# A change to a kernel

A Trainium2 kernel in raw Bass. Each change is traced through the code before it is run; then its result is given, and at the end why.

## The inputs

From the reference program:

~~~python
kernel_name = 'mk_conv_attn_hybrid_d2_conv_nhwc256_r2_813df9'
~~~

The reference program's inputs, by name, type and shape:

~~~text
x: float32 [2, 32, 32, 128]
L0_conv_qkv_w: float32 [128, 384]
L0_conv_qkv_b: float32 [384]
L0_conv_rpb: float32 [8, 13, 13]
L0_conv_proj_w: float32 [128, 128]
L0_conv_proj_b: float32 [128]
L0_conv_g1_w: float32 [128, 32]
L0_conv_g1_b: float32 [32]
L0_conv_g2_w: float32 [32, 1]
L0_conv_g2_b: float32 [1]
L0_conv_ln_g: float32 [128]
L0_conv_ln_b: float32 [128]
L1_attn_Wt: float32 [128, 32]
L1_attn_Wx: float32 [128, 32]
L1_attn_bh: float32 [32]
L1_attn_Wa: float32 [32, 1]
L1_attn_ba: float32 [1]
L1_ffn_gate_w: float32 [128, 8]
L1_ffn_gate_b: float32 [8]
L1_ffn_w1: float32 [8, 128, 512]
L1_ffn_b1: float32 [8, 512]
L1_ffn_w2: float32 [8, 512, 128]
L1_ffn_b2: float32 [8, 128]
~~~

## The kernel

This version passes the check below. Parts that the changes do not touch are left out, as marked.

~~~python
from contextlib import ExitStack
import numpy as np
import concourse.bass as bass
from concourse import mybir
F32 = mybir.dt.float32
I32 = mybir.dt.int32
U32 = mybir.dt.uint32
ALU = mybir.AluOpType
ACT = mybir.ActivationFunctionType
AX = mybir.AxisListType.X
P = 128
B, HT, WD, C = 2, 32, 32, 128
NT = B * HT * WD
L = HT * WD
ROWS = P // WD
NB = NT // P
# ... lines 17 to 19 left out
NH, HD = 8, 16
HP = 32
# ... lines 22 to 24 left out
KEYS = tuple(rows * WD for rows in KEY_ROWS)
# ... lines 26 to 33 left out
U = 32
DEPTH = 4
GH = C // 4
QPG = P // U
CH = 8
NE, FF = 8, 512
FC = FF // P
CAP = -(-5 * NT // (4 * NE))
TILES = NE * CAP // P
# ... lines 43 to 53 stand in the diff
         ("proj", 2 * C), ("sel", NG),
         ("lng", C), ("lnb", C), ("wt", U), ("wx4", P), ("wa", 2 * U), ("gate", NE), ("gateb", NE),
         ("b1", NE * FC), ("bh", 1), ("ba", 1), ("tri", P), ("first", NE), ("limit", NE), ("ids", NB)]
CST, _n = {}, 0
# ... lines 58 to 64 left out
def first_key(j):
    return (0, (ROWS * (j % BPI) - HALO) * WD, L - KEYS[BOTTOM])[kind_of(j)]
def value_block(j, c):
    return (c, 4 + j % BPI - 1 + c, 2 + c)[kind_of(j)]
def value_tokens(n):
    img, k = divmod(n, VB)
    return img * L + ((0, P, L - 2 * P, L - P)[k] if k < 4 else WD + (k - 4) * P)
# ... lines 72 to 81 left out
class Chain:
    def __init__(self, eng, sem):
        self.eng, self.sem, self.n = eng, sem, 0
    def __call__(self, instruction):
        self.n += 1
        instruction.then_inc(self.sem, 1)
        self.eng.wait_ge(self.sem, self.n)
    def end(self):
        self.eng.sem_clear(self.sem)
# ... lines 91 to 166 left out
def query_block(t, phase):
    return next((p for p in range(NB) if phase_step(p, phase) == t), None)
# ... lines 169 to 176 left out
    return n + sum(phase_step(p, 5) < t for p in range(NB))
def sixth_reads(t):
    n = sum(values_step(2 * j + 1) < t for j in range(BS, NB))
    return n + sum(phase_step(p, 5) < t for p in range(NB))
# ... lines 181 to 187 stand in the diff
        def sem(name):
            return ctx.enter_context(nc.semaphore(name))
        cst = sb("cst", [P, CST_COLS])
        def c_(name, lo=0, hi=None):
            a, b = CST[name]
            return cst[:, a + lo:(a + hi if hi is not None else b)]
# ... lines 194 to 198 left out
        front = sb("front", [P, DEPTH * QPG * L])
        conv = sb("conv", [P, 3 * L + VB * NH * HP])
        q_par = [conv[:, r * L:(r + 1) * L] for r in range(2)]
        kT = conv[:, 2 * L:3 * L]
        vals = conv[:, 3 * L:3 * L + VB * NH * HP].rearrange("p (n h d) -> p n h d", n=VB, h=NH)
        ring = [front[:, i * QPG * L:(i + 1) * QPG * L] for i in range(DEPTH)]
        o = 0
        xe = front[:, o:o + TILES * C].rearrange("p (n c) -> p n c", n=TILES)
        o += TILES * C
        xr = front[:, o:o + TILES * (REC - C)].rearrange("p (n c) -> p n c", n=TILES)
        o += TILES * (REC - C)
        xeT = front[:, o:o + NE * CAP]
        o += NE * CAP
        h = [front[:, o + i * FC * CAP:o + (i + 1) * FC * CAP].rearrange("p (c k) -> p c k", c=FC) for i in range(3)]
# ... lines 213 to 222 stand in the diff
            btab.append(back[:, o:o + NH * k].rearrange("p (h k) -> p h k", h=NH))
            o += NH * k
        btab.append(btab[TOP])
        prob = [back[:, o + i * NG * PW:o + (i + 1) * NG * PW].rearrange("p (g k) -> p g k", g=NG)
                for i in range(3)]
        o += 3 * NG * PW
        pts = [back[:, o + i * NG * PW:o + (i + 1) * NG * PW].rearrange("p (c k) -> p c k", c=PW // P)
               for i in range(2)]
        size = o + 2 * NG * PW
        w1 = back[:, 0:NE * FF].rearrange("p (e f) -> p e f", e=NE)
        w2 = back[:, NE * FF:2 * NE * FF].rearrange("p (e c d) -> p e c d", e=NE, c=FC)
# ... lines 234 to 239 stand in the diff
        mn = [sb(f"mn{i}", [P, NG]) for i in range(3)]
        rzx = [sb(f"rzx{i}", [P, NH * HP]) for i in range(2)]
        sbq = sb("sbq", [P, 2])
        hg2b = sb("hg2b", [P, 1])
        gt = sb("gt", [P, NB])
        k4 = sb("k4", [P, NT])
        q4 = sb("q4", [P, B * L // QPG])
        pm = sb("pm", [P, L])
        g1 = pm[:, 0:L // 2]
# ... lines 249 to 254 left out
        rec = [sb(f"rec{i}", [P, REC]) for i in range(2)]
        xnT = sb("xnT", [P, P])
# ... lines 257 to 262 left out
        mv = sb("mv", [P, 2])
        sv = sb("sv", [P, 1])
        sy = sb("sy", [P, 1])
        sw = sb("sw", [P, 1])
        mx = sb("mx", [P, 1])
# ... lines 268 to 272 left out
        slot = sb("slot", [P, 1])
        slots = [sb(f"slots{i}", [P, 1], U32) for i in range(2)]
        lge = sb("lge", [P, TILES, NE])
        zg = sb("zg", [P, TILES])
        prb = sb("prb", [P, TILES])
        dest = sb("dest", [P, TILES], U32)
        ps = ctx.enter_context(nc.psum_tensor("ps", [P, 8 * 512], F32))
        def bank(i, lo=0, hi=512):
            return ps[:, 512 * i + lo:512 * i + hi]
        ld_cst, ld_rest, ld_x, ld_w = sem("ld_cst"), sem("ld_rest"), sem("ld_x"), sem("ld_w")
        ld_xT = [sem(f"ld_xT{i}") for i in range(4)]
        ld_edge, ld_inner = sem("ld_edge"), sem("ld_inner")
        ones_ready = sem("ones_ready")
        small_ready, pads_ready = sem("small_ready"), sem("pads_ready")
        q_done, k_done, v_done, g1_done = sem("q_done"), sem("k_done"), sem("v_done"), sem("g1_done")
        q_ready, k_ready, v_ready, g1_ready = sem("q_ready"), sem("k_ready"), sem("v_ready"), sem("g1_ready")
        gz_done, gt_ready = sem("gz_done"), sem("gt_ready")
        s_done, n_ready, p_ready, pt_done = sem("s_done"), sem("n_ready"), sem("p_ready"), sem("pt_done")
        ptd_ready, pta_ready, pv_done = sem("ptd_ready"), sem("pta_ready"), sem("pv_done")
        ots_ready, z_done, rz_ready, zt_done = sem("ots_ready"), sem("z_done"), sem("rz_ready"), sem("zt_done")
        otn_ready, proj_done, y_ready = sem("otn_ready"), sem("proj_done"), sem("y_ready")
        pair_done = sem("pair_done")
        turn_done, turn_copied = sem("turn_done"), sem("turn_copied")
        sixth_done, sixth_read = sem("sixth_done"), sem("sixth_read")
        misc_done, misc_read, scratch_read = sem("misc_done"), sem("misc_read"), sem("scratch_read")
        ln_scale, ln_rows, ln_last = sem("ln_scale"), sem("ln_rows"), sem("ln_last")
        t_ready = [sem(f"t_ready{i}") for i in range(4)]
        tT_done, tT_ready = sem("tT_done"), sem("tT_ready")
        k4_done, k4_ready, q4_done, q4_ready = sem("k4_done"), sem("k4_ready"), sem("q4_done"), sem("q4_ready")
        pool_sums, dve_sums, h_ready, h_used = sem("pool_sums"), sem("dve_sums"), sem("h_ready"), sem("h_used")
        least_ready, pm_ready = sem("least_ready"), sem("pm_ready")
        sy_ready, xn_ready, oh_ready, slot_ready = sem("sy_ready"), sem("xn_ready"), sem("oh_ready"), sem("slot_ready")
        last_turned, last_copied = sem("last_turned"), sem("last_copied")
# ... lines 306 to 312 stand in the diff
        ge_ready, prb_ready, b2w_ready, dest_ready = sem("ge_ready"), sem("prb_ready"), sem("b2w_ready"), sem("dest_ready")
        out_st = sem("out_st")
        dve_chain, pool_chain = sem("dve_chain"), sem("pool_chain")
        END = T + 14
# ... lines 317 to 330 left out
        def keys_whole(u):
            return GROUPS[GROUP_AT[u]].half is None
        KEYS_NEEDED = {BIASED[0] + 1: 1, BIASED[1] + 1: 2, T // 2: 4}
        def pool_part(u, n):
            g = GROUPS[GROUP_AT[u]]
            if g.half is not None:
                return (0, HL) if n < 6 else (0, 0)
            if u in HEAVY:
                return (0, L) if n < 2 else (0, HL)
            if g.block < BPI:
                return (0, L) if n < 2 else (0, HL)
            return (0, L) if n < 2 else (0, HL) if n == 2 else (0, 0)
        def slot_bank(k):
            if k >= TILES - 2:
                return bank(k - TILES + 6, 0, P)
# ... lines 346 to 349 left out
        def _(sp):
            sp.dma_start(cst[:, 0:CST_FIRST], cst_d[:, 0:CST_FIRST]).then_inc(ld_cst, 16)
            for i in range(2):
                sp.dma_start(xT[:, i * 512:(i + 1) * 512], xT_d[:, i * 512:(i + 1) * 512]).then_inc(ld_xT[i], 16)
            sp.dma_start(btab[TOP].rearrange("p h k -> p (h k)"), top_d).then_inc(ld_edge, 16)
            for i in range(2, 4):
                sp.dma_start(xT[:, i * 512:(i + 1) * 512], xT_d[:, i * 512:(i + 1) * 512]).then_inc(ld_xT[i], 16)
            sp.dma_start(btab[INNER].rearrange("p h k -> p (h k)"), inner_d).then_inc(ld_inner, 16)
            sp.dma_start(cst[:, CST_FIRST:CST_COLS], cst_d[:, CST_FIRST:CST_COLS]).then_inc(ld_rest, 16)
            sp.dma_start(x_all[:, :, :], x_d.rearrange("(n p) c -> p n c", p=P)).then_inc(ld_x, 16)
            sp.wait_ge(blank_ready, 1)
            sp.dma_start(xbuf_d.rearrange("(n p) c -> p n c", p=P),
                         rec[0][:, None, :].broadcast_to([P, TILES, REC])).then_inc(blank_st, 16)
            for past, table in ((2, bottom_d), (RPI, top_d), (RPI + 2, bottom_d)):
                sp.wait_ge(n_ready, NG * past)
                sp.dma_start(btab[TOP].rearrange("p h k -> p (h k)"), table).then_inc(ld_edge, 16)
            def store(i):
                sp.wait_ge(sixth_read, sixth_reads(phase_step(i, 5) + 1))
                sp.dma_start(out_d[i * P:(i + 1) * P, :], rec[i % 2][:, C:2 * C]).then_inc(t2_st[i % 2], 16)
            past = values_step(NR - 1)
            for i in range(NB):
                if phase_step(i, 5) > past and (i == 0 or phase_step(i - 1, 5) <= past):
                    sp.wait_ge(sixth_done, sixth_writes(past + 1))
# ... lines 373 to 390 stand in the diff
                sp.wait_ge(t2_st[i], 16 * NB // 2)
        @block.gpsimd
        def _(pool):
            nc.gpsimd.memset(vals[:, :, :, HD:HD + 1], 1.0)
# ... lines 395 to 399 left out
            for t in rec:
# ... lines 401 to 404 left out
            def turns(lo, hi):
                y, half, w = lny[:, lo:hi], lnh[:, lo:hi], lnw[:, lo:hi]
                for _ in range(3):
                    chain(nc.gpsimd.tensor_tensor(w, y, half, ALU.mult))
                    chain(nc.gpsimd.tensor_tensor(w, w, y, ALU.mult))
                    chain(nc.gpsimd.tensor_scalar(w, w, -1.5, 1.0, ALU.add, ALU.mult))
                    chain(nc.gpsimd.tensor_tensor(y, w, y, ALU.mult))
                chain.end()
            def scale_rows(n, lo, hi, plain=False):
# ... lines 414 to 416 left out
                for j in range(lo, hi):
                    last = nc.gpsimd.tensor_scalar(y_all[:, j, :], y_all[:, j, :], mvs[:, j, 0:1], lny[:, j:j + 1],
                                                   ALU.subtract, ALU.mult)
                chain(last)
                chain.end()
            def weigh_rows(name, op, lo, hi, done=False):
                rows = y_all[:, lo:hi, :]
# ... lines 424 to 429 left out
            def normal_rows(n, lo, hi, plain=False):
# ... lines 431 to 433 left out
                for j in range(lo, hi):
                    last = nc.gpsimd.tensor_scalar(x_all[:, j, :], y_all[:, j, :], mvs[:, j, 0:1], lny[:, j:j + 1],
                                                   ALU.subtract, ALU.mult)
# ... lines 437 to 440 left out
            weigh_rows("lnb", ALU.add, 0, 4, done=True)
# ... lines 442 to 444 left out
            weigh_rows("lnb", ALU.add, 4, 6, done=True)
            def key_query_sums(u):
                img = GROUPS[GROUP_AT[u]].block // BPI
                if u >= DEPTH:
                    pool.wait_ge(h_used, u - DEPTH + 1)
# ... lines 450 to 452 left out
                for n, (at, k0, keys, m, _, _) in enumerate(tiles_of_unit(u)):
                    lo, hi = pool_part(u, n)
                    if lo < hi and n < own_tiles(u):
                        last = nc.gpsimd.tensor_scalar(ring[u % DEPTH][:, at + lo:at + hi],
                                                       k4[:, img * L + k0 + lo:img * L + k0 + hi], q4[:, m:m + 1],
                                                       1.0, ALU.add, ALU.mult)
                last.then_inc(pool_sums, 1)
            def normed(p):
                r = rec[p % 2]
                pool.wait_ge(sy_ready, p + 1)
                nc.gpsimd.tensor_scalar(r[:, 0:C], r[:, C:2 * C], mv[:, 0:1], sy[:, :], ALU.subtract,
                                        ALU.mult).then_inc(xn_ready, 1)
            def scatter(i):
# ... lines 466 to 471 stand in the diff
            key_query_sums(1)
            key_query_sums(2)
            normal_rows(2, 4, 6)
            key_query_sums(3)
            for t in range(KEYS_1, END):
                p = query_block(t, 12)
                if p is not None:
                    scatter(p)
# ... lines 480 to 486 stand in the diff
                if t == rows_8 + 6:
                    weigh_rows("lng", ALU.mult, 8, 12)
                if t == rows_8 + 7:
                    weigh_rows("lnb", ALU.add, 8, 12, done=True)
# ... lines 491 to 496 left out
                if t == rows_12 + 4:
                    weigh_rows("lnb", ALU.add, 12, 14, done=True)
                if t == rows_14 + 1:
                    scale_rows(5, 14, 15)
                    weigh_rows("lng", ALU.mult, 14, 15)
                    weigh_rows("lnb", ALU.add, 14, 15, done=True)
                if rows_14 + 2 <= t < rows_14 + 4:
                    normal_rows(4, t - rows_14 + 10, t - rows_14 + 11)
                if t == rows_15 + 1:
# ... lines 506 to 508 left out
                    weigh_rows("lnb", ALU.add, 15, NB, done=True)
# ... lines 510 to 531 left out
        def _(pe):
# ... lines 533 to 562 left out
            def score(rho, g, to):
# ... lines 564 to 566 left out
                rows = slice(g * HP, (g + 1) * HP)
# ... lines 568 to 642 left out
            def misc_free(t):
                if misc_uses(t):
                    pe.wait_ge(misc_read, misc_uses(t))
                if scales_before(t):
                    pe.wait_ge(scratch_read, scales_before(t))
            def sums_late(t, j):
# ... lines 649 to 652 left out
                head_sums(j).then_inc(misc_done, 1)
# ... lines 654 to 661 left out
            def spread_late(t, j):
                pe.wait_ge(rz_ready, j + 1)
                misc_free(t)
                spread_sums(j).then_inc(misc_done, 1)
# ... lines 666 to 673 left out
            def project_late(t, j):
                misc_free(t)
                project_heads(j).then_inc(misc_done, 1)
# ... lines 677 to 679 left out
                    last = nc.tensor.transpose(bank(to, k * P, (k + 1) * P), x_all[:, 4 * half + k, :], c_("ident"))
# ... lines 681 to 740 left out
            def energies(t, half):
# ... lines 742 to 755 left out
                if half:
                    last.then_inc(h_used, 1)
            def energies_last():
                n = GROUP_AT[T - 1]
                for k, (at, _, _, _, row, c) in enumerate(tiles_of_unit(T - 1)):
                    pe.wait_ge(h_ready, T + k)
                    for half in range(2):
                        last = nc.tensor.matmul(bank(half)[c * U:(c + 1) * U, :],
                                                c_("wa", U - QPG - QPG * row, 2 * U - QPG - QPG * row),
                                                ring[(T - 1) % DEPTH][:, at + half * HL:at + (half + 1) * HL],
                                                start=(row == 0), stop=(row == CH - 1))
                last.then_inc(h_used, 1)
            def turn_main(p, half):
# ... lines 769 to 775 left out
                for k in range(4):
                    last = nc.tensor.transpose(bank(to, k * P, (k + 1) * P),
                                               pm[:, (4 * half + k) * P:(4 * half + k + 1) * P], c_("ident"))
                last.then_inc(turn_done if to == 4 else last_turned, 1)
            def attend(t, p):
# ... lines 781 to 783 left out
                for k in range(BPI):
                    if p == NB - 1 and k == BPI // 2:
                        pe.wait_ge(last_copied, 1)
                    last = nc.tensor.matmul(bank(6, 2 * P, 2 * P + C + 1), ptm[:, k, :], x_one[:, p // BPI * BPI + k, :],
# ... lines 788 to 796 stand in the diff
            def counts(t, p):
                pe.wait_ge(oh_ready, p + 1)
                misc_free(t)
                at = bank(7, NH + NE, NH + 2 * NE)
                nc.tensor.matmul(at, c_("tri"), oh[:, :], start=True, stop=False)
                nc.tensor.matmul(at, ones[:, :], osum[:, :], start=False, stop=True).then_inc(misc_done, 1)
            def keep_clock(n, to):
                for _ in range(n):
                    nc.tensor.matmul(bank(to, 0, P), c_("ident"), c_("tri"), start=True, stop=True)
            for t in range(END):
                if t == 1:
                    keep_clock(16, 6)
# ... lines 809 to 816 left out
                if rho is not None:
# ... lines 818 to 865 left out
                p = query_block(t, 5)
                if p is not None:
                    attend(t, p)
                    if p == NB - 1:
                        keep_clock(10, 3)
                p = query_block(t, 8)
                if p is not None:
                    turn_normed(t, p)
                p = query_block(t, 9)
                if p is not None:
                    logits(t, p)
                p = query_block(t, 10)
                if p is not None:
# ... lines 879 to 881 left out
                if t < T - 1:
                    energies(t, 0)
                    energies(t, 1)
                if t == T - 1:
                    energies_last()
                    keep_clock(8, 3)
                for half in range(2):
# ... lines 889 to 902 stand in the diff
                        last.then_inc(xeT_done, 1)
            def first_product(e):
                pe.wait_ge(xeT_ready, e + 1)
                for c in range(FC):
                    if e:
                        pe.wait_ge(h_out, FC * (e - 1) + c + 1)
                    nc.tensor.matmul(bank(c, 0, CAP), w1[:, e, c * P:(c + 1) * P], xeT[:, e * CAP:(e + 1) * CAP],
                                     start=True, stop=True).then_inc(w1_done, 1)
# ... lines 911 to 913 left out
            def second_product(e):
                pe.wait_ge(h_out, FC * (e + 1))
                for k in tiles_of(e):
# ... lines 917 to 919 left out
                        if k % 5 == 2:
                            slot_product(e - 1, k, 0, 2 * P, HALF, c)
                        row, at, n = next(part[1:] for part in parts_of(e) if part[0] == k)
                        last = slot_product(e, k, row, at, n, c)
# ... lines 924 to 936 stand in the diff
            act.wait_ge(small_ready, 1)
            def query_rows(img, i, r, frm):
                act.wait_ge(q_done, 4 * img + 2 * i + r + 1)
                nc.scalar.activation(q_par[r][:, i * 512:(i + 1) * 512], bank(frm), ACT.Identity,
                                     bias=sbq[:, r:r + 1], scale=SCALE).then_inc(q_ready, 1)
            def soften(rho, gs):
                j, r = divmod(rho, 2)
                n = KEYS[kind_of(j)]
                for g in gs:
                    act.wait_ge(n_ready, NG * rho + g + 1)
                    p = prob[rho % 3][:, g, 0:n]
                    nc.scalar.activation(p, p, ACT.Exp, bias=mn[rho % 3][:, g:g + 1],
                                         scale=-1.0).then_inc(p_ready, 1)
            def turned(rho, c):
# ... lines 951 to 953 left out
                nc.scalar.activation(pts[rho % 2][:, c, :], bank(turn_bank(rho, c)), ACT.Copy).then_inc(pta_ready, 1)
            def heads_out(j):
# ... lines 956 to 958 left out
                nc.scalar.activation(ots[j % 2][:, :], bank(6, 0, 2 * P), ACT.Copy).then_inc(ots_ready, 1)
            def tokens_out(half, frm):
                act.wait_ge(tT_done, half + 1)
                nc.scalar.activation(xT[:, half * 512:(half + 1) * 512], bank(frm), ACT.Copy).then_inc(tT_ready, 1)
            def keys_out(half, frm):
                act.wait_ge(k4_done, half + 1)
                nc.scalar.activation(k4[:, half * 512:(half + 1) * 512], bank(frm), ACT.Copy).then_inc(k4_ready, 1)
# ... lines 966 to 970 left out
            for rho in range(RS):
# ... lines 972 to 985 left out
                if rho == 1:
                    act.wait_ge(gz_done, 1)
                    nc.scalar.activation(gt[:, :].rearrange("p (g k) -> p k g", g=NG),
                                         bank(7, 0, NB).rearrange("p (k g) -> p k g", g=NG), ACT.Tanh,
                                         bias=hg2b[:, :], scale=0.5).then_inc(gt_ready, 1)
# ... lines 991 to 993 left out
            def hidden_units(t):
                tiles, own = tiles_of_unit(t), own_tiles(t)
                if own < len(tiles):
# ... lines 997 to 999 left out
                    if t >= DEPTH:
                        act.wait_ge(h_used, t - DEPTH + 1)
                    for at, k0, keys, m, _, _ in tiles[own:]:
                        last = nc.scalar.activation(ring[t % DEPTH][:, at:at + keys], k4[:, k0:k0 + keys], ACT.Tanh,
                                                    bias=q4[:, m:m + 1])
                if own:
                    to = tiles[own][0] if own < len(tiles) else QPG * L
# ... lines 1007 to 1009 left out
                    if t == T - 1:
                        for at, _, keys, _, _, _ in tiles:
                            part = ring[t % DEPTH][:, at:at + keys]
                            nc.scalar.activation(part, part, ACT.Tanh).then_inc(h_ready, 1)
                        return
                    last = nc.scalar.activation(ring[t % DEPTH][:, 0:to], ring[t % DEPTH][:, 0:to], ACT.Tanh)
                last.then_inc(h_ready, 1)
            def soften_main(p):
                act.wait_ge(least_ready, FINAL[p] + 1)
                lo = 0
                if p == NB - 1:
                    for half in range(2):
                        part = pm[:, half * HL:(half + 1) * HL]
                        nc.scalar.activation(part, part, ACT.Exp, bias=nmin[:, :], scale=-1.0).then_inc(pm_ready, 1)
                    act.wait_ge(last_turned, 1)
                    act.wait_ge(sixth_done, sixth_writes(phase_step(p - 1, 5) + 1))
                    nc.scalar.activation(ptm[:, 4:8, :].rearrange("p k q -> p (k q)"), bank(5),
                                         ACT.Copy).then_inc(last_copied, 1)
                    return
                if GROUPS[FINAL[p]].half is not None:
# ... lines 1030 to 1038 stand in the diff
                    act.wait_ge(k_done, 3)
                    nc.scalar.activation(kT[:, 0:512], bank(5), ACT.Identity, bias=c_("bk")).then_inc(k_ready, 1)
                p = query_block(t, 2)
                if p is not None:
                    soften_main(p)
                rho = round_at(t - 2, begin)
                if rho is not None:
                    soften(rho, (0, 1))
                rho = round_at(t - 3, begin)
                if rho is not None:
                    soften(rho, (2, 3))
            def turned_slots(q):
                for i in range(2):
                    act.wait_ge(xeT_done, 2 * q + i + 1)
                    n, at = (3 - i) * P, (5 * q + 3 * i) * P
                    nc.scalar.activation(xeT[:, at:at + n], bank(4 + i, 0, n), ACT.Copy).then_inc(xeT_ready, 1)
            def rectified(e):
                if e >= 3:
                    act.wait_ge(w2_done, (e - 3) // 2 * 5 + (3 if e % 2 else 5))
                for c in range(FC):
                    act.wait_ge(w1_done, FC * e + c + 1)
                    nc.scalar.activation(h[e % 3][:, c, :], bank(c, 0, CAP), ACT.Relu,
                                         bias=c_("b1", e * FC + c, e * FC + c + 1)).then_inc(h_out, 1)
            def gate_exps(half):
                act.wait_ge(ld_xr[half], 16)
                nc.scalar.activation(lge[:, half * 10:(half + 1) * 10, :], xr[:, half * 10:(half + 1) * 10, C:C + NE],
# ... lines 1065 to 1078 stand in the diff
            nc.vector.memset(ones[:, :], 1.0).then_inc(ones_ready, 1)
            dve.wait_ge(ld_cst, 16)
            nc.vector.tensor_scalar(sbq[:, :], cst[:, CST["bqe"][0]:CST["bqo"][1]], SCALE, None,
                                    ALU.mult).then_inc(small_ready, 1)
            nc.vector.tensor_scalar(hg2b[:, :], c_("g2b"), 0.5, None, ALU.mult)
            def key_rows(i, frm):
                dve.wait_ge(k_done, i + 1)
                at = i % 2 * 512
                nc.vector.tensor_scalar(kT[:, at:at + 512], bank(frm), c_("bk"), None, ALU.add).then_inc(k_ready, 1)
            def query_rows(i, r, frm):
                dve.wait_ge(q_done, 2 * i + r + 1)
                at = i % 2 * 512
                nc.vector.tensor_scalar(q_par[r][:, at:at + 512], bank(frm), SCALE, sbq[:, r:r + 1], ALU.mult,
                                        ALU.add).then_inc(q_ready, 1)
            def value_rows(group, frm):
                img, n = divmod(4 * group, VB)
                return nc.vector.tensor_tensor(vals[:, n:n + 4, :, 0:HD],
                                               bank(frm).rearrange("p (n h d) -> p n h d", n=4, h=NH),
                                               c_("bv").rearrange("p (h d) -> p h d", h=NH)[:, None, :, :].broadcast_to(
                                                   [P, 4, NH, HD]), ALU.add).then_inc(v_ready, 1)
            def bias_score(rho, g, frm):
# ... lines 1100 to 1106 left out
                nc.vector.tensor_tensor_reduce(out=prob[rho % 3][:, g, 0:n], in0=bank(frm, 0, n),
                                               in1=btab[kind][:, 2 * g + r, :], scale=-1.0, scalar=3e38,
                                               op0=ALU.add, op1=ALU.min,
                                               accum_out=mn[rho % 3][:, g:g + 1]).then_inc(n_ready, 1)
# ... lines 1111 to 1140 left out
            def inverse_late(t, j):
                dve.wait_ge(misc_done, misc_uses(t + 1))
# ... lines 1143 to 1145 left out
                dve.sem_inc(misc_read, 1)
# ... lines 1147 to 1155 left out
            def scaled_late(t, j):
                dve.wait_ge(misc_done, misc_uses(t + 1))
                scale_heads(j).then_inc(misc_read, 1)
# ... lines 1159 to 1164 left out
            def gated_late(t, j):
                dve.wait_ge(misc_done, misc_uses(t + 1))
                gate_heads(j).then_inc(misc_read, 1)
# ... lines 1168 to 1178 left out
            def scale(lo, hi, half, w):
# ... lines 1180 to 1188 left out
            def scale_late(t, lo, hi):
                if misc_uses(t + 1):
                    dve.wait_ge(misc_done, misc_uses(t + 1))
# ... lines 1192 to 1199 left out
            def weigh_rows(lo, hi):
                rows = y_all[:, lo:hi, :]
# ... lines 1202 to 1257 left out
            def key_query_sums(u):
                if u >= DEPTH:
                    dve.wait_ge(h_used, u - DEPTH + 1)
# ... lines 1261 to 1270 left out
            def least(n):
                g = GROUPS[n]
                p = g.block
                dve.wait_ge(h_used, g.last + 1)
                if g.half == 0:
                    k = p % BPI
                    nc.vector.tensor_tensor_reduce(out=pmh[:, k, :], in0=bank(n % 2), in1=c_("ba").broadcast_to([P, HL]),
                                                   scale=-1.0, scalar=3e38, op0=ALU.add, op1=ALU.min,
                                                   accum_out=nmh[:, k:k + 1]).then_inc(least_ready, 1)
# ... lines 1280 to 1282 left out
                if g.half == 1:
                    link(nc.vector.tensor_tensor_reduce(out=pm[:, HL:L], in0=bank(n % 2), in1=c_("ba").broadcast_to([P, HL]),
                                                        scale=-1.0, scalar=3e38, op0=ALU.add, op1=ALU.min,
                                                        accum_out=nml[:, :]))
# ... lines 1287 to 1290 left out
                nc.vector.tensor_tensor_reduce(out=pm[:, :], in0=ps[:, 0:L], in1=c_("ba").broadcast_to([P, L]),
                                               scale=-1.0, scalar=3e38, op0=ALU.add, op1=ALU.min,
                                               accum_out=nmin[:, :]).then_inc(least_ready, 1)
# ... lines 1294 to 1299 left out
            def attended(t, p):
                r = rec[p % 2]
                dve.wait_ge(sixth_done, sixth_writes(t + 1))
                if p >= 2:
                    dve.wait_ge(scattered[p % 2], 16 * (p // 2))
# ... lines 1305 to 1308 left out
                link(nc.vector.scalar_tensor_tensor(r[:, C:2 * C], bank(6, 2 * P, 2 * P + C), rzm[:, :], y_all[:, p, :],
                                                    ALU.mult, ALU.add))
                dve.sem_inc(sixth_read, 1)
                if p:
# ... lines 1313 to 1327 stand in the diff
                dve.wait_ge(misc_done, misc_uses(t + 1))
                nc.vector.tensor_copy(xnT[:, :], bank(7, 3 * P, 4 * P)).then_inc(misc_read, 1)
# ... lines 1330 to 1337 stand in the diff
                dve.sem_inc(oh_ready, 1)
                link(nc.vector.tensor_scalar(rec[p % 2][:, 2 * C:2 * C + NE], lg, mx[:, :], None, ALU.subtract))
                dve.sem_inc(misc_read, 1)
                link.end()
            def slotted(t, p):
                cum, oha, past = (bank(7, at, at + NE) for at in (NH + NE, 72, 80))
                dve.wait_ge(misc_done, misc_uses(t + 1))
                if p >= 2:
                    dve.wait_ge(scattered[p % 2], 16 * (p // 2))
                link(nc.vector.tensor_tensor(over[:, :], cum, c_("limit"), ALU.is_gt))
                link(nc.vector.scalar_tensor_tensor(past, over[:, :], NOWHERE, cum, ALU.mult, ALU.add))
                link(nc.vector.tensor_tensor_reduce(out=past, in0=past, in1=oh[:, :], scale=1.0, scalar=0.0,
# ... lines 1350 to 1355 stand in the diff
            def tokens_out(half, frm):
                dve.wait_ge(tT_done, half + 1)
                nc.vector.tensor_copy(xT[:, half * 512:(half + 1) * 512], bank(frm)).then_inc(tT_ready, 1)
            def keys_out(half, frm):
# ... lines 1360 to 1380 left out
            for t in range(KEYS_1, END):
                for half in range(2):
                    p = query_block(t - 1, 2 + half)
                    if p is not None and (p < NB - 1 or half == 0):
                        turned_main(p, half)
                if t == KEYS_1:
                    tokens_out(1, 3)
                    dve.wait_ge(q4_done, 2)
                    nc.vector.tensor_scalar(q4[:, P:2 * P], bank(2, 0, P), c_("bh"), None, ALU.add).then_inc(q4_ready, 1)
# ... lines 1390 to 1392 left out
                if t == KEYS_2:
                    keys_out(2, 2)
                    dve.wait_ge(q4_done, 3)
                    nc.vector.tensor_scalar(q4[:, 2 * P:3 * P], bank(3, 0, P), c_("bh"), None, ALU.add).then_inc(q4_ready, 1)
                if t == rows_15 + 3:
                    tokens_out(3, 3)
                if t == rows_15 + 4:
                    dve.wait_ge(q4_done, 4)
                    nc.vector.tensor_scalar(q4[:, 3 * P:4 * P], bank(3, 0, P), c_("bh"), None, ALU.add).then_inc(q4_ready, 1)
# ... lines 1402 to 1429 left out
                if rho is not None and rho % 2:
                    heads_out_late(t, rho // 2)
                j = block_at(t, sums_step)
                if j is not None:
                    inverse_late(t, j)
                j = block_at(t, spread_step)
                if j is not None:
                    scaled_late(t, j)
                j = block_at(t, project_step)
                if j is not None:
                    gated_late(t, j)
                p = query_block(t, 5)
                if p is not None:
                    attended(t, p)
                p = query_block(t, 6)
# ... lines 1445 to 1451 stand in the diff
                    route(t, p)
                p = query_block(t, 10)
                if p is not None:
                    slotted(t, p)
                if t == rows_8:
                    dve.wait_ge(misc_read, misc_uses(t))
# ... lines 1458 to 1462 left out
                if t == rows_12:
                    dve.wait_ge(misc_read, misc_uses(t))
# ... lines 1465 to 1470 left out
                if t == rows_14:
                    dve.wait_ge(misc_read, misc_uses(t))
# ... lines 1473 to 1478 left out
                if t == rows_15:
                    dve.wait_ge(misc_read, misc_uses(t))
# ... lines 1481 to 1493 left out
            def weights(half):
                lo, hi = half * 10, (half + 1) * 10
                dve.wait_ge(ld_xr[half], 16)
                nc.vector.tensor_copy(dest[:, lo:hi], xr[:, lo:hi, C + NE]).then_inc(dest_ready, 1)
                dve.wait_ge(ge_ready, half + 1)
                link(nc.vector.tensor_reduce(zg[:, lo:hi], lge[:, lo:hi, :], AX, ALU.add))
# ... lines 1500 to 1502 left out
            def slots_out(e):
# ... lines 1504 to 1506 left out
                for group in groups:
                    for k in group:
                        dve.wait_ge(w2_done, group[-1] + 1)
                        nc.vector.scalar_tensor_tensor(ye[:, k, :], slot_bank(k), prb[:, k:k + 1], b2w[:, k, :],
                                                       ALU.mult, ALU.add).then_inc(ye_ready, 1)
# ... lines 1512 to 1521 stand in the diff
                    link.end()
            weights(0)
            for e in range(NE):
# ... lines 1525 to 1527 left out
def _layouts(i):
    f = np.float32
    a = {k: np.asarray(v) for k, v in i.items()}
    rows = lambda v: np.broadcast_to(v.reshape(1, -1), (P, v.size))
    col = lambda v: v.reshape(-1, 1)
    qkv, qb = a["L0_conv_qkv_w"], a["L0_conv_qkv_b"]
    heads = lambda v, par: np.where(np.arange(C).reshape(1, C) // HD % 2 == par, v, f(0))
    proj = np.zeros((NG, HP, 2, C), f)
    proj[:, :HD] = a["L0_conv_proj_w"].reshape(NG, 2, HD, C).transpose(0, 2, 1, 3)
    proj[0, HD, 0] = a["L0_conv_proj_b"]
    sel = np.zeros((NG, HP, NG), f)
    sel[np.arange(NG), HD, np.arange(NG)] = 1.0
    wa = np.zeros((QPG, U, 2 * U), f)
    for g in range(QPG):
        wa[g, :, U - QPG + g] = a["L1_attn_Wa"][:, 0]
    b1 = a["L1_ffn_b1"].reshape(NE, FC, P).transpose(2, 0, 1)
    b2 = np.broadcast_to(a["L1_ffn_b2"][:, None, :], (NE, CAP, C)).reshape(TILES, P, C).transpose(1, 0, 2)
    g2 = np.zeros((NG, GH, NG), f)
    g2[np.arange(NG), :, np.arange(NG)] = a["L0_conv_g2_w"].reshape(1, GH)
    parts = {
        "wqe": heads(qkv[:, :C], 0), "wqo": heads(qkv[:, :C], 1), "wk": qkv[:, C:2 * C], "wv": qkv[:, 2 * C:],
        "g1w": a["L0_conv_g1_w"], "bqe": col(heads(qb[None, :C], 0)), "bqo": col(heads(qb[None, :C], 1)),
        "bk": col(qb[C:2 * C]), "bv": rows(qb[2 * C:]), "ident": np.eye(P, dtype=f), "bg1": col(np.tile(a["L0_conv_g1_b"], NG)),
        "g2w": g2.reshape(P, NG), "g2b": rows(a["L0_conv_g2_b"]), "proj": proj.reshape(P, 2 * C),
        "sel": sel.reshape(P, NG), "lng": rows(a["L0_conv_ln_g"]),
        "lnb": rows(a["L0_conv_ln_b"]), "wt": a["L1_attn_Wt"], "wx4": np.tile(a["L1_attn_Wx"], (1, QPG)),
        "wa": wa.reshape(P, 2 * U), "gate": a["L1_ffn_gate_w"], "gateb": rows(a["L1_ffn_gate_b"]),
        "b1": b1.reshape(P, NE * FC),
        "bh": col(np.tile(a["L1_attn_bh"], QPG)), "ba": rows(a["L1_attn_ba"]),
        "tri": np.triu(np.ones((P, P), f)), "first": rows(np.arange(NE, 0, -1).astype(f)),
        "limit": rows((np.arange(1, NE + 1) * CAP + 0.5).astype(f)),
        "ids": (np.arange(NB)[None, :] * P + np.arange(P)[:, None]).astype(f),
    }
    cst = np.concatenate([np.ascontiguousarray(parts[n], dtype=f) for n, _ in _COLS], axis=1)
    rpb = a["L0_conv_rpb"]
    tables = []
    for j in (0, 1, BPI - 1):
        kind, r0 = kind_of(j), ROWS * j
        k0 = first_key(j) // WD
        table = np.full((ROWS, WD, NH, KEY_ROWS[kind], WD), -BIG, f)
# ... lines 1568 to 1574 left out
        tables.append(table.reshape(P, NH * KEYS[kind]))
    x = a["x"].reshape(NT, C)
    return {
        "cst": cst, "xT": np.ascontiguousarray(x.T), "x": np.ascontiguousarray(x),
        "top": tables[TOP], "inner": tables[INNER], "bottom": tables[BOTTOM],
# ... lines 1580 to 1585 stand in the diff
    from concourse.bass_utils import run_bass_kernel_spmd
    arrays = {f"in_{k}": v for k, v in _layouts(inputs).items()}
    nc = bacc.Bacc("TRN2", target_bir_lowering=False, num_devices=1)
    args = [nc.dram_tensor(n, v.shape, mybir.dt.from_np(v.dtype), kind="ExternalInput").ap() for n, v in arrays.items()]
    out = nc.dram_tensor("out", (NT, C), F32, kind="ExternalOutput").ap()
    xbuf = nc.dram_tensor("xbuf", (NE * CAP, REC), F32, kind="Internal").ap()
    program(nc, *args, xbuf, out)
    r = run_bass_kernel_spmd(nc, [arrays], core_ids=[0])
    return r.results[0]["out"].reshape(B, HT, WD, C)
~~~

## The check

Each version is built for the chip and then run in the instruction-level simulator with its race detector on. The run must end, and the outputs must be finite and agree with the reference within bounds. A version can fail by a data race, a semaphore race, a deadlock, NaN or inf, wrong values, a read of memory that it has not written, or a refusal by the build. The simulator fills memory that was never written with NaN and refuses most reads of bytes that still belong to an earlier tile.

## Change 1, to the kernel above

~~~diff
--- before.py
+++ after.py
@@ -43,11 +43,11 @@
 HALF = CAP - 2 * P
 REC = 272
 NOWHERE = 1e6
+PLACED = 5
 HL = L // 2
 BPH = BPI // 2
 T = NB * CH
 BIG = 1e30
-FLT_MAX = float(np.finfo(np.float32).max)
 SCALE = float(HD) ** -0.5
 _COLS = [("wqe", C), ("wqo", C), ("wk", C), ("wv", C), ("g1w", GH), ("bqe", 1), ("bqo", 1), ("bk", 1), ("bg1", 1),
          ("g2w", NG), ("g2b", 1), ("bv", C), ("ident", P),
@@ -181,7 +181,7 @@
 def misc_uses(t):
     n = sum((sums_step(j) < t) + (spread_step(j) < t) + (project_step(j) < t) for j in range(BS, NB))
     return n + sum(phase_step(p, k) < t for p in range(NB) for k in (8, 9, 10))
-def program(nc, cst_d, xT_d, x_d, top_d, inner_d, bottom_d, w1_d, w2_d, b2_d, xbuf_d, out_d):
+def program(nc, cst_d, xT_d, x_d, top_d, inner_d, bottom_d, w1_d, w2_d, b2_d, count_d, xbuf_d, out_d):
     with ExitStack() as ctx:
         def sb(name, shape, dt=F32):
             return ctx.enter_context(nc.sbuf_tensor(name, shape, dt))
@@ -213,10 +213,10 @@
         o += 3 * FC * CAP
         ye = front[:, o:o + TILES * C].rearrange("p (n c) -> p n c", n=TILES)
         o += TILES * C
-        high, low, fill, good = (front[:, o + i * 3 * C:o + (i + 1) * 3 * C].rearrange("p (n c) -> p n c", n=3)
-                                 for i in range(4))
+        clip, fill, good = (front[:, o + i * 3 * C:o + (i + 1) * 3 * C].rearrange("p (n c) -> p n c", n=3)
+                            for i in range(3))
         good = good.bitcast(U32)
-        assert o + 12 * C <= DEPTH * QPG * L
+        assert o + 9 * C <= DEPTH * QPG * L
         back = sb("back", [P, NH * (KEYS[TOP] + KEYS[INNER]) + 5 * NG * PW])
         o, btab = 0, []
         for k in KEYS[:2]:
@@ -234,6 +234,10 @@
         o = 2 * NE * FF
         b2w = back[:, o:o + TILES * C].rearrange("p (n c) -> p n c", n=TILES)
         o += TILES * C
+        count = back[:, o:o + PLACED * P]
+        o += PLACED * P
+        place = back[:, o:o + PLACED * P]
+        o += PLACED * P
         assert o <= size
         ots = [sb(f"ots{i}", [P, 2 * P]) for i in range(2)]
         otn = [sb(f"otn{i}", [P, 2 * P]) for i in range(2)]
@@ -306,7 +310,8 @@
         blank_ready, blank_st, ld_b2 = sem("blank_ready"), sem("blank_st"), sem("ld_b2")
         t2_st = [sem(f"t2_st{i}") for i in range(2)]
         scattered = [sem(f"scattered{i}") for i in range(2)]
-        ld_xe, ld_xr = [sem(f"ld_xe{i}") for i in range(4)], [sem(f"ld_xr{i}") for i in range(2)]
+        centred, place_ready, ld_count = sem("centred"), sem("place_ready"), sem("ld_count")
+        ld_xe, ld_xr = [sem(f"ld_xe{i}") for i in range(3)], [sem(f"ld_xr{i}") for i in range(2)]
         xeT_done, xeT_ready = sem("xeT_done"), sem("xeT_ready")
         w1_done, h_out = sem("w1_done"), sem("h_out")
         w2_done, ye_ready, y_out = sem("w2_done"), sem("ye_ready"), sem("y_out")
@@ -373,18 +378,19 @@
                     sp.dma_start(w1, w1_d.rearrange("p (e f) -> p e f", e=NE)).then_inc(ld_w, 16)
                     sp.dma_start(w2, w2_d.rearrange("p (e c d) -> p e c d", e=NE, c=FC)).then_inc(ld_w, 16)
                     sp.dma_start(b2w, b2_d.rearrange("p (n c) -> p n c", n=TILES)).then_inc(ld_b2, 16)
+                    sp.dma_start(count, count_d).then_inc(ld_count, 16)
                 store(i)
-            sp.wait_ge(h_used, T)
-            for i in range(2):
-                sp.wait_ge(scattered[i], 16 * NB // 2)
             def fetch(to, lo, hi, c0, c1, done):
                 src = xbuf_d[lo * P:hi * P, c0:c1].rearrange("(n p) c -> p n c", p=P)
                 sp.dma_start(to[:, lo:hi, :], src).then_inc(done, 16)
-            fetch(xe, 0, 3, 0, C, ld_xe[0])
-            fetch(xe, 3, 5, 0, C, ld_xe[1])
-            fetch(xe, 5, 10, 0, C, ld_xe[2])
+            sp.wait_ge(h_used, T)
+            for i in range(2):
+                sp.wait_ge(scattered[i], 16 * (NB // 2 - i))
+            fetch(xe, 0, PLACED, 0, C, ld_xe[0])
+            sp.wait_ge(scattered[1], 16 * NB // 2)
+            fetch(xe, 5, 10, 0, C, ld_xe[1])
             fetch(xr, 0, 10, C, REC, ld_xr[0])
-            fetch(xe, 10, TILES, 0, C, ld_xe[3])
+            fetch(xe, 10, TILES, 0, C, ld_xe[2])
             fetch(xr, 10, TILES, C, REC, ld_xr[1])
             sp.wait_ge(out_st, 16 * TILES)
             for i in range(2):
@@ -466,6 +472,9 @@
                 pool.wait_ge(slot_ready, i + 1)
                 if i == 0:
                     pool.wait_ge(blank_st, 16)
+                if i == NB - 1:
+                    pool.wait_ge(xn_ready, NB)
+                    pool.wait_ge(ld_xe[0], 16)
                 nc.gpsimd.indirect_dma_start(xbuf_d, bass.IndirectOffsetOnAxis(ap=slots[i % 2][:, :], axis=0),
                                              rec[i % 2][:, :], None, bounds_check=NE * CAP - 1,
                                              oob_is_err=False).then_inc(scattered[i % 2], 16)
@@ -480,7 +489,7 @@
                 for u in sums_at(t):
                     key_query_sums(u)
                 p = query_block(t, 6)
-                if p is not None and p < NB - 1:
+                if p is not None:
                     normed(p)
                 if rows_8 + 2 <= t < rows_8 + 6:
                     scale_rows(3, t - rows_8 + 6, t - rows_8 + 7)
@@ -788,9 +797,13 @@
                                             start=(k == 0), stop=(k == BPI - 1))
                 last.then_inc(sixth_done, 1)
             def turn_normed(t, p):
-                pe.wait_ge(xn_ready, p + 1)
+                if p < NB - 1:
+                    pe.wait_ge(xn_ready, p + 1)
+                else:
+                    pe.wait_ge(centred, 1)
                 misc_free(t)
-                nc.tensor.transpose(bank(7, 3 * P, 4 * P), rec[p % 2][:, 0:C], c_("ident")).then_inc(misc_done, 1)
+                nc.tensor.transpose(bank(7, 3 * P, 4 * P), rec[p % 2][:, 0:C] if p < NB - 1 else pm[:, 0:C],
+                                    c_("ident")).then_inc(misc_done, 1)
             def logits(t, p):
                 misc_free(t)
                 nc.tensor.matmul(bank(7, NH, NH + NE), xnT[:, :], c_("gate"), start=True, stop=True).then_inc(misc_done, 1)
@@ -889,14 +902,22 @@
                     p = query_block(t, 2 + half)
                     if p is not None:
                         turn_main(p, half)
-            keep_clock(28, 3)
+            def place_slots():
+                pe.wait_ge(ld_xe[0], 16)
+                for k in range(PLACED):
+                    nc.tensor.matmul(bank(4 + k // 3, k % 3 * P, (k % 3 + 1) * P), xe[:, k, :], c_("ident"),
+                                     start=(k % 3 == 0), stop=False)
+                keep_clock(6, 3)
+                pe.wait_ge(xn_ready, NB)
+                for i in range(2):
+                    pe.wait_ge(place_ready, i + 1)
+                    n = (3 - i) * P
+                    nc.tensor.matmul(bank(4 + i, 0, n), rec[(NB - 1) % 2][:, 0:C], place[:, 3 * i * P:3 * i * P + n],
+                                     start=False, stop=True).then_inc(xeT_done, 1)
             def turn_slots(q):
-                if q:
-                    pe.wait_ge(ld_xe[2 if q == 1 else 3], 16)
-                    pe.wait_ge(xeT_ready, 2 * q)
+                pe.wait_ge(ld_xe[1 if q == 1 else 2], 16)
+                pe.wait_ge(xeT_ready, 2 * q)
                 for k in range(5):
-                    if q == 0 and k in (0, 3):
-                        pe.wait_ge(ld_xe[k // 3], 16)
                     last = nc.tensor.transpose(bank(4 + k // 3, k % 3 * P, (k % 3 + 1) * P), xe[:, 5 * q + k, :],
                                                c_("ident"))
                     if k in (2, 4):
@@ -924,13 +945,13 @@
                     last.then_inc(w2_done, 1)
             pe.wait_ge(ld_w, 32)
             pe.wait_ge(misc_read, misc_uses(END))
-            turn_slots(0)
+            place_slots()
             first_product(0)
             for e in range(NE):
+                if e + 1 < NE:
+                    first_product(e + 1)
                 if e % 2 == 0 and e + 2 < NE:
                     turn_slots(e // 2 + 1)
-                if e + 1 < NE:
-                    first_product(e + 1)
                 second_product(e)
         @block.scalar
         def _(act):
@@ -1030,9 +1051,14 @@
                     lo = HL
                     nc.scalar.activation(pm[:, 0:HL], pmh[:, p % BPI, :], ACT.Exp, bias=nmin[:, :], scale=-1.0)
                 nc.scalar.activation(pm[:, lo:L], pm[:, lo:L], ACT.Exp, bias=nmin[:, :], scale=-1.0).then_inc(pm_ready, 1)
+            def centred_out(t):
+                act.wait_ge(misc_done, misc_uses(t + 1))
+                nc.scalar.activation(xnT[:, :], bank(7, 3 * P, 4 * P), ACT.Copy).then_inc(misc_read, 1)
             for t in range(END):
                 if t < T:
                     hidden_units(t)
+                if query_block(t, 8) == NB - 1:
+                    centred_out(t)
                 if t == 0:
                     query_rows(1, 0, 0, 3)
                     query_rows(1, 0, 1, 4)
@@ -1065,14 +1091,13 @@
                                      ACT.Exp).then_inc(ge_ready, 1)
             turned_slots(0)
             rectified(0)
-            gate_exps(0)
             for e in range(NE):
+                if e + 1 < NE:
+                    rectified(e + 1)
                 if e % 2 == 0 and e + 2 < NE:
                     turned_slots(e // 2 + 1)
-                if e + 1 < NE:
-                    rectified(e + 1)
-                if e == 0:
-                    gate_exps(1)
+                if e < 2:
+                    gate_exps(e)
         @block.vector
         def _(dve):
             link = Chain(dve, dve_chain)
@@ -1313,15 +1338,14 @@
                     dve.wait_ge(xn_ready, p)
                 link(nc.vector.bn_stats(stats[:, :], r[:, C:2 * C]))
                 link(nc.vector.bn_aggr(mv[:, :], stats[:, :]))
+                if p == NB - 1:
+                    nc.vector.tensor_scalar(pm[:, 0:C], r[:, C:2 * C], mv[:, 0:1], None, ALU.subtract).then_inc(centred, 1)
                 link(nc.vector.tensor_scalar(sv[:, :], mv[:, 1:2], 1e-5, 0.5, ALU.add, ALU.mult))
                 link.end()
             def normed(p):
                 r = rec[p % 2]
                 rsqrt_one(nc, link, sy[:, :], sv[:, :], sw[:, :])
                 dve.sem_inc(sy_ready, 1)
-                if p == NB - 1:
-                    nc.vector.tensor_scalar(r[:, 0:C], r[:, C:2 * C], mv[:, 0:1], sy[:, :], ALU.subtract,
-                                            ALU.mult).then_inc(xn_ready, 1)
                 nc.vector.tensor_copy(r[:, 2 * C + NE:2 * C + NE + 1], c_("ids", p, p + 1))
                 link.end()
             def turned_normed(t):
@@ -1330,8 +1354,12 @@
             def route(t, p):
                 dve.wait_ge(misc_done, misc_uses(t + 1))
                 lg, oha = bank(7, 64, 64 + NE), bank(7, 72, 72 + NE)
-                link(nc.vector.tensor_tensor_reduce(out=lg, in0=bank(7, NH, NH + NE), in1=c_("gateb"), scale=1.0,
-                                                    scalar=-3e38, op0=ALU.add, op1=ALU.max, accum_out=mx[:, :]))
+                if p < NB - 1:
+                    link(nc.vector.tensor_tensor_reduce(out=lg, in0=bank(7, NH, NH + NE), in1=c_("gateb"), scale=1.0,
+                                                        scalar=-3e38, op0=ALU.add, op1=ALU.max, accum_out=mx[:, :]))
+                else:
+                    link(nc.vector.scalar_tensor_tensor(lg, bank(7, NH, NH + NE), sy[:, :], c_("gateb"), ALU.mult, ALU.add))
+                    link(nc.vector.tensor_reduce(mx[:, :], lg, AX, ALU.max))
                 link(nc.vector.scalar_tensor_tensor(oha, lg, mx[:, :], c_("first"), ALU.is_equal, ALU.mult))
                 link(nc.vector.tensor_reduce(ohw[:, :], oha, AX, ALU.max))
                 link(nc.vector.tensor_scalar(oh[:, :], oha, ohw[:, :], None, ALU.is_equal))
@@ -1350,6 +1378,12 @@
                                                     op0=ALU.mult, op1=ALU.add, accum_out=slot[:, :]))
                 link(nc.vector.tensor_scalar(slots[p % 2][:, :], slot[:, :], -1.0, None, ALU.add))
                 dve.sem_inc(slot_ready, 1)
+                if p == NB - 1:
+                    dve.wait_ge(ld_count, 16)
+                    for i in range(2):
+                        a = slice(3 * i * P, 3 * i * P + (3 - i) * P)
+                        nc.vector.tensor_scalar(place[:, a], count[:, a], slot[:, :], None,
+                                                ALU.is_equal).then_inc(place_ready, 1)
                 link(nc.vector.scalar_tensor_tensor(osum[:, :], oha, ohw[:, :], osum[:, :], ALU.is_equal, ALU.add))
                 dve.sem_inc(misc_read, 1)
                 link.end()
@@ -1445,7 +1479,7 @@
                 if p is not None:
                     normed(p)
                 p = query_block(t, 8)
-                if p is not None:
+                if p is not None and p < NB - 1:
                     turned_normed(t)
                 p = query_block(t, 9)
                 if p is not None:
@@ -1512,10 +1546,9 @@
                     n = len(group)
                     y = ye[:, group[0]:group[0] + n, :]
                     dve.wait_ge(ye_ready, group[-1] + 1)
-                    nc.vector.tensor_scalar(high[:, 0:n, :], y, FLT_MAX, 1e4, ALU.is_gt, ALU.mult)
-                    link(nc.vector.tensor_scalar(low[:, 0:n, :], y, -FLT_MAX, -1e4, ALU.is_lt, ALU.mult))
+                    link(nc.vector.tensor_scalar(clip[:, 0:n, :], y, -1e4, 1e4, ALU.max, ALU.min))
                     nc.vector.tensor_scalar(good[:, 0:n, :], y, 0.0, 0.0, ALU.mult, ALU.is_equal)
-                    link(nc.vector.tensor_tensor(fill[:, 0:n, :], high[:, 0:n, :], low[:, 0:n, :], ALU.add))
+                    link(nc.vector.scalar_tensor_tensor(fill[:, 0:n, :], y, 0.0, clip[:, 0:n, :], ALU.min, ALU.max))
                     link(nc.vector.copy_predicated(fill[:, 0:n, :], good[:, 0:n, :], y))
                     nc.vector.tensor_tensor(y, fill[:, 0:n, :], xr[:, group[0]:group[0] + n, 0:C],
                                             ALU.add).then_inc(y_out, n)
@@ -1580,6 +1613,7 @@
         "w1": np.ascontiguousarray(a["L1_ffn_w1"].transpose(1, 0, 2)).reshape(C, NE * FF),
         "w2": np.ascontiguousarray(a["L1_ffn_w2"].reshape(NE, FC, P, C).transpose(2, 0, 1, 3)).reshape(P, NE * FC * C),
         "b2": np.ascontiguousarray(b2).reshape(P, TILES * C),
+        "count": np.ascontiguousarray(rows(np.arange(1, PLACED * P + 1).astype(f))),
     }
 def kernel(**inputs):
     import concourse.bacc as bacc
~~~

### Trace

1. Hunks in order.
 - `PLACED = 5` comes in and `FLT_MAX` goes.
 - `program` gains `count_d`.
 - `high`/`low` become `clip` in `front`.
 - `count` and `place` (640 columns each) are carved from `back`.
 - Semaphores `centred`, `place_ready`, `ld_count` are added and `ld_xe` shrinks to 3.
 - SP loads `count` and fetches `xe` tiles 0-4 before the last scatter.
 - Pool's last scatter gains two waits, and Pool now normalises block 15.
 - PE transposes `pm[:, 0:C]` for block 15 (bank 7), `place_slots` fills banks 4 and 5, and `first_product`/`turn_slots` swap.
 - ACT gains `centred_out`; `rectified`, `turned_slots` and `gate_exps` are reordered.
 - DVE writes centred rows, scales logits by `sy`, builds `place`, and has a new clip.
 - `_layouts` gains `count`.

2. Space in `back`. `2*NE*FF` = 8192, `b2w` ends at 10752, `count` at 11392, `place` at 12032. The size rests on `KEY_ROWS` and `PW`, whose lines are left out. With `first_key` and `value_tokens` suggesting top keys of 224 or 256, inner 320 and `PW` 384, the size is 8·544+7680 = 12032 or 8·576+7680 = 12288. Either satisfies `assert o <= size`, at worst exactly. `front` shrinks by 3·C.

3. Does `count` land on live bytes? The tail of `back` is `pts`, read by the value matmuls. The DMA stands after `sp.wait_ge(sixth_done, sixth_writes(past + 1))` with `past = values_step(NR - 1)`, so the last value matmul has completed; `b2w` already reached into `pts[1]` under that wait. `place` is written by DVE after `dve.wait_ge(ld_count, 16)`, which carries the same order.

4. Early fetch against scatters. Even blocks 0..14 give `scattered[0]` = 128; odd blocks 1..13 give `scattered[1]` = 112. SP waits for 128 and `16 * (8 - 1)` = 112, then fetches tiles 0-4. Could block 15's scatter write xbuf meanwhile? Pool waits `ld_xe[0]` ≥ 16 first. Is that a cycle? SP's fetch needs `h_used` = T and scatters 0..14, none of which depends on scatter 15. Fetches of tiles 5-19 and of `xr` follow `scattered[1]` ≥ 128. The `xe` bytes are ring bytes, free once `h_used` = T.

5. `xn_ready` for block 15. It was DVE's; now Pool's `normed(15)` waits `sy_ready` ≥ 16 and increments to 16. Inputs `mv` and `r[:, C:2*C]` are chained writes before that, and no later block overwrites `mv` or `sy`. `rec[1]` was released by `attended(15)`'s wait on `scattered[1]` ≥ 112. PE's transpose no longer links scatter 15 to this write, but `pool.wait_ge(xn_ready, NB)` does, and PE repeats it before reading `rec[1]`.

6. `pm[:, 0:C]`. Who still reads it when DVE overwrites it? PE's `turn_main(15, ·)` transposes. DVE waited `sixth_done`, set by `attend(15)`, which depends on the copies of those transposes. ACT's exponentials preceded them. `mv` comes from a linked `bn_aggr`. PE's transpose follows `pe.wait_ge(centred, 1)`.

7. `centred_out`. ACT waits `misc_done` ≥ `misc_uses(t + 1)`, copies bank 7 columns 384..511 to `xnT`, and increments `misc_read`. Two engines now raise `misc_read`: can a wait be met by the wrong one? PE's `misc_free(t)` demands every earlier use; DVE's increments precede PE's transpose, ACT's follows it, and `logits(15)` waits for it before DVE's next. The chain is total unless another misc use shares that step. The phase tables are left out; block 15 ends the unit sequence, eight units per block, so block 14 phase 10 falling on block 15 phase 8 is not shown by any line. `xnT`'s old readers are covered by the `misc_done` count. `query_block` returning None does not equal 15.

8. Bank 7 collision. Two engines in one bank and quadrant are an error, by the Trainium skill's PSUM page. `misc_free` holds the transpose until `slotted`/`route` of earlier blocks have incremented `misc_read` after their chained last PSUM access. DVE skips `turned_normed` for 15 and enters `route(15)` only after `logits(15)`, which waits for ACT's read. No overlap appears.

9. Logits algebra. `xnT` holds x − mean, so the product times `sy` per token plus `gateb` equals the normal logits. `scalar_tensor_tensor` has one PSUM tensor input and one SBUF, output fp32 in PSUM: legal. `mx` is then a linked reduce, as the later lines need.

10. `place`. `tri` with its diagonal gives a 1-based `slot`, and `slots` = slot − 1. `count` runs 1..640, so column s is 1 where slot − 1 = s. Overflowed rows carry 1e6 and match nothing. Slices are 0:384 and 384:640, with `place_ready` 1 and 2; `slot` is linked before them.

11. PSUM accumulation in `place_slots`. Bank 4: k=0 starts and clears the whole bank's bits; k=1, 2 without start find clear bits and overwrite. The 384-column product then adds on set bits, all 128 partitions. Bank 5: k=3 starts, k=4 overwrites, 256 columns add. The skill's PSUM page says a start clears the whole 2 KiB bank, so the single start per bank is right; `keep_clock(6, 3)` touches only bank 3. `xe.T @ ident` is the transpose. Slots of block 15 must be zero in the blank: the `rec` fill lines are left out, yet a padding row's features and gate values naturally come from that fill. No visible line contradicts zero.

12. Expert pipeline. PE: `first_product(1)` needs `xeT_ready` 2 and `h_out` from expert 0; `turn_slots(1)` uses `ld_xe[1]`, then `second_product(0)`. ACT: `rectified(1)`, `turned_slots(1)`, `gate_exps(0)`. Middle: PE e=2 runs `first_product(3)` (`xeT_ready` 4) and `turn_slots(2)`; ACT's `rectified(3)` wants `w2_done` ≥ 3, met in `second_product(1)`. Last: `rectified(7)` wants 13, met in `second_product(5)`, before `first_product(7)` at e=6. `gate_exps(1)` follows `rectified(2)`, which needs `first_product(2)`, behind `second_product(0)` on PE; DVE's call of `weights(1)` is left out, but the first tiles reuse no slot bank. No cycle.

13. Clip. +inf: clip 1e4, min(inf,0)=0, max gives 1e4. −inf gives −1e4. Finite `y` replaces fill through `good`. `clip` is linked before its reader; `good` precedes a linked op, with its wait, before `copy_predicated`.

14. `count` is the dict's last key and `count_d` the last input before `xbuf`, so the arguments match.

15. Riskiest access: block 15's scatter against the early read of xbuf, closed by `pool.wait_ge(ld_xe[0], 16)`. Second is the blank rows' content and the unseen phase table. No printed line yields a failure, so a pass is forecast.

Verdict before the run: it passes the check (chance of passing: 86 in 100).

### Result

The version passed the check. It also gave the right result on a Trainium2 chip.

## Why change 1 passed

A near version failed with a data race:

~~~text
RaceCondition: Single-core race (core 0)
READ(rec1) without proper synchronization with prior op WRITE(rec1) which is Pool instruction #545, but this READ is only synchronized with Pool instructions through #543. The current op is SDMA packets on SWDGE queue 0 (qPoolDynamic) engines 0,1,2,3,4,5,6,7,8,9,10,11,12,13,14,15 (#15 on engine 0).
[cut]
~~~

From that version to this one:

~~~diff
--- before.py
+++ after.py
@@ -474,4 +474,5 @@
                     pool.wait_ge(blank_st, 16)
                 if i == NB - 1:
+                    pool.wait_ge(xn_ready, NB)
                     pool.wait_ge(ld_xe[0], 16)
                 nc.gpsimd.indirect_dma_start(xbuf_d, bass.IndirectOffsetOnAxis(ap=slots[i % 2][:, :], axis=0),
~~~

The weakest place is block 15's scatter, which reads `rec[1]` after Pool has written its first C columns.

For blocks 0 to 14 the order goes round through other engines. Pool's `normed` increments `xn_ready`, PE's `turn_normed` waits for it before it transposes `rec`, and the `misc_done` chain leads on to `slot_ready`, for which `scatter` waits. In the kernel before the change, block 15 had the same path, with DVE as the writer.

The change moves block 15's write to Pool and lets PE transpose `pm[:, 0:C]` after `centred`. `slot_ready` therefore no longer implies that the write to `rec[1]` has landed. `pool.wait_ge(xn_ready, NB)` restores the order: only block 15's write can bring the semaphore to 16.

The near version lacked just that line. Its message names a READ of rec1 by SWDGE packets against Pool's WRITE, instruction #545, with order known only through #543. The message quotes no source lines, but the added wait stands only before block 15's scatter and is met only by `normed(15)`'s increment, so the pair is those two.

The deciding rule comes from the message: issue from the writer's own queue does not order a DMA's read after that write. The Trainium skill's GPSIMD page agrees as far as it goes: completion gates only what waits on the semaphore. The near version on a chip: not run.

The trace in hindsight. Step 5 decided it: it saw that the transpose "no longer links scatter 15 to this write" and named the wait that does. One remark, in step 3, does not fit the printed lines; it did not bear on the verdict. Step 15 ranked the early xbuf read first, while the only run of a broken neighbour hit the `rec[1]` read; step 4's closing of the xbuf read still holds.

Step 2 guessed the table sizes, and step 3's remark that `b2w` reached into `pts[1]` holds only for its 224-key case. The printed lines point to 256: the bottom table is loaded into `btab[TOP]`, its first key is `L - KEYS[BOTTOM]`, and its first value block starts at `L - 2 * P`. With 256 and `PW` 384, `pts[1]` begins at 10752, where `b2w` ends, so `b2w` reached only into `pts[0]` and `count` is the first load into `pts[1]`; the wait on `sixth_done` covers both. Step 7's phase table, step 11's blank rows and step 12's slot banks and `weights(1)` call rest on left-out lines. The pass settles that the build accepted the space and that this run met no race, deadlock or wrong value there. The chip run adds a right result, without showing the left-out lines.

To carry over. When a change makes Pool the writer of a buffer that a Pool-issued DMA then reads, or reroutes the other engine's read that used to carry the order, check that the DMA's issue still follows the write's completion, by a wait, directly or through a chain, or by an explicit drain.
